# A change to a kernel

A Trainium2 kernel in raw Bass. Each change is traced through the code before it is run; then its result is given, and at the end why.

## The inputs

The reference program's inputs, by name, type and shape:

~~~text
L0_attn_x: float32 [4, 1024, 128]
L0_attn_qkv_w: float32 [128, 16, 192]
L0_attn_qkv_b: float32 [16, 192]
L0_attn_out_w: float32 [16, 64, 128]
L0_attn_out_b: float32 [128]
L0_ffn_w_gate: int32 [384, 128]
L0_ffn_w_up: int32 [384, 128]
L0_ffn_w_down: int32 [128, 384]
L1_attn_ln_w: float32 [128]
L1_attn_ln_b: float32 [128]
L1_attn_w_slow: float32 [128, 3088]
L1_attn_w_out: float32 [1024, 128]
L1_ffn_Wg: float32 [128, 8]
L1_ffn_W1: float32 [8, 128, 256]
L1_ffn_b1: float32 [8, 256]
L1_ffn_W2: float32 [8, 256, 128]
L1_ffn_b2: float32 [8, 128]
~~~

## The kernel

This version passes the check below. Parts that the changes do not touch are left out, as marked.

~~~python
import math
from contextlib import ExitStack
import concourse.bass as bass
from concourse import mybir
F32 = mybir.dt.float32
F32R = mybir.dt.float32r
BF16 = mybir.dt.bfloat16
I32 = mybir.dt.int32
ALU = mybir.AluOpType
ACT = mybir.ActivationFunctionType
AX = mybir.AxisListType
P = 128
E = 128
B, S = 4, 1024
ROWS = S // P
H, D = 16, 64
PAIRS = H // 2
HID = 384
NHID = HID // P
X, XH, NXB = 8, 256, 2
TOP = 2
QG = 2
GB = ROWS // QG
EPS = 1e-5
SCALE = D ** -0.5
INT_SCALE = 1.0 / 127.0
MASKED = -0.7 * 3.4028234663852886e38
COLUMNS = 2 * PAIRS + X * NXB + 2
def block_kernel(nc, x, qkv_w, qkv_b, out_w, out_b, w_gate, w_up, w_down, ln_w, ln_b, w_slow, w_out,
                 Wg, W1, b1, W2, b2, out):
    top = ExitStack()
    with top:
        def sem(name):
            return top.enter_context(nc.semaphore(name))
# ... lines 35 to 38 left out
        pair = [psum("pair0", [P, 1024]), psum("pair1", [P, 1024])]
        flip = [psum("flip0", [P, 512]), psum("flip1", [P, 512])]
        accum = psum("accum", [P, 512])
        misc = psum("misc", [P, 512])
        x1 = sbuf("x1", [P, B, ROWS, E])
        ident = sbuf("ident", [P, P])
        columns = sbuf("columns", [P, COLUMNS])
        minus_half = sbuf("minus_half", [P, ROWS])
        eps = sbuf("eps", [P, ROWS])
# ... lines 48 to 66 left out
STEP_ROWS = (7,), (6, 0), (5, 1), (4, 2), (3,)
LAST = len(STEP_ROWS) - 1
LAST_BANK = 0
ROW_ORDER = (2, 1, 0, 3), (0, 1, 2, 3)
FLIP_BANK = {(3, 1, 0): 1, (3, 0, 0): 0, (3, 0, 1): 0, (3, 1, 1): 1, (4, 1, 0): 0, (0, 0, 1): 1, (0, 1, 1): 0, (0, 0, 0): 0, (4, 0, 0): 1, (1, 0, 0): 0, (0, 1, 0): 1, (1, 1, 0): 1, (1, 1, 1): 0, (2, 1, 0): 1, (1, 0, 1): 0, (2, 0, 0): 0, (2, 1, 1): 1, (2, 0, 1): 0}
def step_of(row):
    return next(s for s, rows in enumerate(STEP_ROWS) if row in rows)
def place_of(row):
    rows = STEP_ROWS[step_of(row)]
# ... lines 76 to 85 left out
    def __init__(self, order, last=()):
        self.order, self.at, n = order, {}, 0
# ... lines 88 to 92 left out
        self.met = 0
# ... lines 94 to 102 left out
        self.order, self.at, self.met = order, {key: n + 1 for n, key in enumerate(order)}, 0
# ... lines 104 to 108 left out
def layer0(block, sem, sbuf, kept, early, shared, b2_sb, x, qkv_w, qkv_b, out_w, out_b, w_gate, w_up, w_down, ln_w, ln_b, w_slow, w_out, Wg, b1, late):
    nrm, hat, nrm_T, h_T, score, score_T, U, one_col, earlier, var1, neg1, rstd1, shift1, small, e_buf, qs = early
    xn, w_qk, xnT, qk_sb = shared
    pair, flips, accum, misc, x1, ident, columns, minus_half, eps = kept
# ... lines 113 to 144 left out
    ], last=EARLY)
# ... lines 146 to 160 left out
    with ctx:
# ... lines 162 to 164 left out
        stage = sb("stage", [COLUMNS, P])
# ... lines 166 to 169 left out
        gate_T, up_T, down_T = sb("gate_T", [P, HID]), sb("up_T", [P, HID]), sb("down_T", [P, HID])
        stats = sb("stats", [P, ROWS, 6])
        mv = sb("mv", [P, B, ROWS, 2])
        rstd = sb("rstd", [P, B, ROWS])
        v_sb = sb("v_sb", [P, 2, ROWS, 4 * D])
        neg_max = sb("neg_max", [P, 2, ROWS, 2])
        row_sum = sb("row_sum", [P, 2, ROWS, 2])
        recip = sb("recip", [P, 2, ROWS, 2])
        probs = sb("probs", [P, 2, 2, S])
        probs_last = sb("probs_last", [P, 2, 512])
        slots = sb("slots", [P, (2 * ROWS + 1) * 512])
        slots_last = sb("slots_last", [P, 2, GB, P])
# ... lines 182 to 187 stand in the diff
        x_loaded = [sem(f"x{b}_loaded") for b in range(B)]
# ... lines 189 to 195 stand in the diff
        branch_ready, ffn_added = sem("branch_ready"), sem("ffn_added")
        scores_ready, max_ready, probs_ready = sem("scores_ready"), sem("max_ready"), sem("probs_ready")
        flipped, flip_kept = [sem("flipped0"), sem("flipped1")], [sem("flip0_kept"), sem("flip1_kept")]
# ... lines 199 to 203 left out
        ones_made, u_cleared, score_cleared = sem("ones_made"), sem("u_cleared"), sem("score_cleared")
        earlier_step, earlier_made, b2_cleared = sem("earlier_step"), sem("earlier_made"), sem("b2_cleared")
# ... lines 206 to 211 stand in the diff
            at = ROWS * 512 * h + 512 * GB * f
            col = P * (STEP_ROWS[step][0] - GB)
            return slots[:, at:at + GB * 512].rearrange("p (k q) -> p k q", q=512)[:, :, col:col + P]
        def done(u):
# ... lines 216 to 222 stand in the diff
            sp.dma_start(raw[:, 2, :], w_down).then_inc(ints_loaded, 16)
            for c in range(2):
                sp.dma_start(stage[c * PAIRS:(c + 1) * PAIRS, :].rearrange("n (h d) -> n h d", h=2),
                             qkvb_v[c]).then_inc(stage_loaded, 16)
            sp.dma_start(stage[2 * PAIRS:2 * PAIRS + X * NXB, :], b1.rearrange("x (j p) -> (x j) p", p=P)).then_inc(stage_loaded, 16)
            sp.dma_start(stage[COLUMNS - 2:COLUMNS - 1, :], ln_w.unsqueeze(0)).then_inc(stage_loaded, 16)
            sp.dma_start(stage[COLUMNS - 1:COLUMNS, :], ln_b.unsqueeze(0)).then_inc(stage_loaded, 16)
            for b in range(1, B):
                sp.dma_start(x1[:, b, :, :], x_v[b]).then_inc(x_loaded[b], 16)
            sp.dma_start(outb_bc[:], out_b.unsqueeze(0).broadcast_to([P, E])).then_inc(small_loaded, 16)
            for c in range(2):
                sp.dma_start(w_qk[:, c, :].rearrange("p (h d) -> p h d", h=H), qkv_v[c]).then_inc(qk_loaded, 16)
            sp.dma_start(w_v[:].rearrange("p (h d) -> p h d", h=H), qkv_v[2]).then_inc(v_loaded, 16)
            sp.dma_start(bv_bc[:].rearrange("p (h d) -> p h d", h=H),
                         qkv_b[:, 2 * D:3 * D].unsqueeze(0).broadcast_to([P, H, D])).then_inc(v_loaded, 16)
            sp.dma_start(outw_sb[:], out_w.rearrange("(n h) d e -> (h d) n e", h=2)).then_inc(outw_loaded, 16)
            slow_v = w_slow.rearrange("e (h f) -> e h f", h=H)
            for c in range(3):
                sp.dma_start(slow_sb[:, c, :].rearrange("p (h d) -> p h d", h=H),
                             slow_v[:, :, c * D:(c + 1) * D]).then_inc(late_loaded, 16)
            sp.dma_start(beta_w[:].unsqueeze(2), slow_v[:, :, 3 * D:3 * D + 1],
                         allow_slow_non_contiguous=True).then_inc(late_loaded, 16)
            sp.dma_start(wout_sb[:], w_out.rearrange("(n p) e -> p n e", p=P)).then_inc(late_loaded, 16)
            sp.dma_start(wg_sb[:], Wg).then_inc(late_loaded, 16)
        @block.gpsimd
        def _(pool):
            pool.memset(ident[:], 0.0).then_inc(const_step, 1)
            pool.wait_ge(const_step, 1)
            pool.affine_select(out=ident[:], in_=ident[:], compare_op=ALU.not_equal, fill=1.0, base=0,
                               pattern=[[-1, P]], channel_multiplier=1).then_inc(ident_made, 1)
            pool.memset(minus_half[:], -0.5).then_inc(const_step, 1)
            pool.memset(mask[:], 0.0).then_inc(const_step, 1)
# ... lines 255 to 270 stand in the diff
                add_bias(b - 1)
            add_bias(B - 1)
# ... lines 273 to 279 left out
            def second_deviation(b):
                var, two = var1[:, b, :, 1], rstd1[:, :, b, :]
                pool.wait_ge(second_var, 2 * (b + 1))
                pool.tensor_tensor(two[:, 0, :], var, eps[:], ALU.add)
                pool.tensor_scalar(two[:, 1, :], var, 1.0 + EPS, EPS * EPS, ALU.mult, ALU.add)
                pool.tensor_scalar(neg1[:, b, :], var1[:, b, :, 0], -1.0, None, ALU.mult).then_inc(second_step, 1)
                pool.wait_ge(second_step, 2 * b + 1)
                pool.tensor_tensor(two, two, minus_half[:].unsqueeze(1).broadcast_to([P, 2, ROWS]), ALU.pow).then_inc(second_step, 1)
                pool.wait_ge(second_step, 2 * b + 2)
                pool.tensor_tensor(shift1[:, :, b, :], two, neg1[:, b, :].unsqueeze(1).broadcast_to([P, 2, ROWS]),
                                   ALU.mult).then_inc(second_rstd, 1)
            def scale(u, row, h):
# ... lines 292 to 295 left out
                part = probs_last[:, h, :] if step_of(row) == LAST else probs[:, h, step_of(row) % 2, lo:hi]
                pool.wait_ge(recip_ready, recips_at(u, row))
                pool.tensor_scalar(part, part, recip[:, u % 2, row, h:h + 1], 0.0, ALU.mult, ALU.add).then_inc(scaled, 1)
# ... lines 299 to 321 left out
        def _(act):
# ... lines 323 to 332 left out
            def keep_first(key):
                n = P * (B - 1)
                act.wait_ge(misc_made, misc_at(UNITS, *key))
                if key == EARLY[0]:
                    act.activation(nrm_T[:, 0:n], misc[:, 0:n], ACT.Copy).then_inc(misc_kept, 1)
                else:
                    act.activation(h_T[:, 0:n], misc[:, 0:n], ACT.Identity, bias=columns[:, COLUMNS - 1:COLUMNS],
                                   scale=columns[:, COLUMNS - 2:COLUMNS - 1]).then_inc(misc_kept, 1)
            def keep_part(u, c, half):
# ... lines 342 to 345 left out
                act.wait_ge(misc_made, misc_at(u, "qk", c, half))
                bias = (bq8, bk)[c][:, u % PAIRS:u % PAIRS + 1]
                act.activation(qk_sb[:, u % 2, c, 512 * half:512 * (half + 1)], misc[:], ACT.Identity, bias=bias,
                               scale=(SCALE, 1.0)[c]).then_inc(misc_kept, 1)
            def softmax(u, row, h):
# ... lines 351 to 356 left out
                if step == LAST:
                    dst, before, owner = probs_last[:, h, :], LAST, u - 1
                else:
                    dst = probs[:, h, step % 2, lo:hi]
# ... lines 361 to 367 left out
            def keep_att(u, g):
# ... lines 369 to 373 left out
                act.activation(att_T[:, g, :], accum[:], ACT.Copy).then_inc(att_kept, 1)
            def first_norms():
                n = at_of(0)
                act.wait_ge(second_rstd, B - 1)
                for k, dst in enumerate((nrm, hat)):
                    for s in range(B - 1):
                        last = act.activation(dst[:, s, :], x1[:, s, n, :], ACT.Identity, bias=shift1[:, k, s, n:n + 1],
                                              scale=rstd1[:, k, s, n:n + 1])
# ... lines 382 to 416 left out
            def keep_xnT(b):
                act.wait_ge(xn_flipped, 2 * b + 2)
                act.activation(xnT[:, b, 512:1024], flips[1][:], ACT.Copy).then_inc(xnT_act, 1)
            def silu(b, j):
                act.wait_ge(gate_ready, b * NHID + j + 1)
# ... lines 422 to 428 stand in the diff
            silu(0, 2)
            silu(1, 0)
            silu(1, 1)
            keep_xnT(2)
            silu(1, 2)
            act.wait_ge(bq_scaled, 1)
            silu(2, 0)
            silu(2, 1)
            keep_xnT(3)
# ... lines 438 to 446 left out
        def _(dve):
# ... lines 448 to 457 left out
            def keep_first(key):
                n = P * (B - 1)
                dve.wait_ge(misc_made, misc_at(UNITS, *key))
                if key == EARLY[0]:
                    dve.tensor_copy(nrm_T[:, 0:n], misc[:, 0:n]).then_inc(misc_kept, 1)
                else:
                    dve.tensor_scalar(h_T[:, 0:n], misc[:, 0:n], columns[:, COLUMNS - 2:COLUMNS - 1], columns[:, COLUMNS - 1:COLUMNS],
                                      ALU.mult, ALU.add).then_inc(misc_kept, 1)
            def keep_part(u, c, half):
# ... lines 467 to 470 left out
                dve.wait_ge(misc_made, misc_at(u, "qk", c, half))
                bias = (bq8, bk)[c][:, u % PAIRS:u % PAIRS + 1]
                dve.tensor_scalar(qk_sb[:, u % 2, c, 512 * half:512 * (half + 1)], misc[:], (SCALE, 1.0)[c], bias,
                                  ALU.mult, ALU.add).then_inc(misc_kept, 1)
            def cover(u, row, h):
# ... lines 476 to 480 left out
                dve.tensor_tensor(pair[h][:, hi - P:hi], pair[h][:, hi - P:hi], mask[:], ALU.add).then_inc(covered, 1)
# ... lines 482 to 490 left out
            def keep_values(u, i):
# ... lines 492 to 496 left out
                dve.tensor_tensor(v_sb[:, w % 2, 2 * c:2 * c + 2, :], misc[:].rearrange("p (r d) -> p r d", r=2),
                                  bv_bc[:, n * 2 * D:(n + 2) * 2 * D].unsqueeze(1).broadcast_to([P, 2, 4 * D]),
                                  ALU.add).then_inc(misc_kept, 1)
# ... lines 500 to 505 left out
            def keep_att(u, g):
# ... lines 507 to 511 left out
                dve.tensor_copy(att_T[:, g, :], accum[:]).then_inc(att_kept, 1)
# ... lines 513 to 524 left out
            def add_part(u, g):
# ... lines 526 to 530 left out
                rows = x1[:, u // PAIRS, GB * g:GB * (g + 1), :]
                dve.tensor_tensor(rows, misc[:].rearrange("p (r e) -> p r e", r=GB), rows, ALU.add).then_inc(misc_kept, 1)
# ... lines 533 to 537 left out
            def unit(u):
# ... lines 539 to 543 left out
                cover(u, 7, 0)
                cover(u, 7, 1)
                invert(u - 1, 3)
# ... lines 547 to 553 stand in the diff
                maximum(u, 0, 0)
                cover(u, 6, 0)
                invert(u, 7)
                maximum(u, 6, 0)
                cover(u, 6, 1)
# ... lines 559 to 564 stand in the diff
                invert(u, 6)
                cover(u, 1, 0)
                cover(u, 1, 1)
# ... lines 568 to 570 left out
                maximum(u, 5, 0)
                keep_values(u + 1, 1)
                cover(u, 5, 1)
# ... lines 574 to 579 stand in the diff
                cover(u, 2, 1)
                cover(u, 4, 0)
                maximum(u, 2, 1)
# ... lines 583 to 591 left out
                cover(u, 3, 0)
                maximum(u, 3, 0)
                cover(u, 3, 1)
# ... lines 595 to 609 stand in the diff
                    dve.wait_ge(xn_flipped, 2 * (b - 1))
                for r in range(ROWS):
                    last = dve.tensor_scalar(xn[:, b % 2, r, :], x1[:, b, r, :], mv[:, b, r, 0:1], rstd[:, b, r:r + 1],
                                             ALU.subtract, ALU.mult)
                last.then_inc(xn_ready, 1)
            def keep_xnT(b):
                dve.wait_ge(xn_flipped, 2 * b + 1)
                dve.tensor_copy(xnT[:, b, 0:512], flips[0][:]).then_inc(xnT_dve, 1)
# ... lines 618 to 648 stand in the diff
            statistics(2)
            norm(2)
            multiply(1, 0)
            add_branch(0)
            multiply(1, 1)
            keep_xnT(2)
            multiply(1, 2)
            dve.wait_ge(v_loaded, 32)
            dve.wait_ge(bq_scaled, 1)
            statistics(3)
            norm(3)
            multiply(2, 0)
            keep_part(0, 0, 1)
            add_branch(1)
            multiply(2, 1)
            keep_part(0, 1, 0)
            keep_xnT(3)
            multiply(2, 2)
# ... lines 667 to 673 stand in the diff
                unit(u)
# ... lines 675 to 693 stand in the diff
            def hidden(b, j):
                n = b * NHID + j
                for h, w_T in enumerate((gate_T, up_T)):
                    if h == 0 and n:
# ... lines 698 to 716 stand in the diff
                pe.wait_ge(misc_kept, use - 1)
                pe.wait_ge(first_normed, 2)
                for s in range(B - 1):
                    last = pe.transpose(misc[:, P * s:P * (s + 1)], src[:, s, :], ident[:])
                last.then_inc(misc_made, 1)
            def project(u, c, half):
                if u == UNITS and ("qk", c, half) in EARLY:
                    flip_first(("qk", c, half), (nrm, hat)[EARLY.index(("qk", c, half))])
                if done(u):
                    return
                use = misc_at(u, "qk", c, half)
                misc_at.meet(u, "qk", c, half)
# ... lines 729 to 731 left out
                pe.matmul(misc[:], lhsT=w_qk[:, c, P * n:P * (n + 1)], rhs=xnT[:, u // PAIRS, 512 * half:512 * (half + 1)],
# ... lines 733 to 746 left out
            def score(u, step, bank):
# ... lines 748 to 750 left out
                if step == 0:
                    pe.wait_ge(misc_kept, max(misc_at(u, "qk", c, half) for c in range(2) for half in range(2)))
# ... lines 753 to 758 left out
                rows = [r for r in STEP_ROWS[step] if bank in banks_of(r)]
                for r in rows:
                    lo, hi = place_of(r)
                    a, z = max(lo, 512 * bank), min(hi, 512 * (bank + 1))
                    heads = [(h, slice(D * h, D * (h + 1))) for h in range(2)]
                    for h, part in heads:
                        last = pe.matmul(pair[h][:, a:z], lhsT=q[part, P * r:P * (r + 1)], rhs=k[part, a - lo:z - lo],
                                         start=True, stop=True)
                last.then_inc(scores_ready, 1)
            def flip(u, step, h, f, bank):
# ... lines 769 to 771 left out
                rows = [r for r in STEP_ROWS[step] if step == LAST or (place_of(r)[0] < 512 * (f + 1) and place_of(r)[1] > 512 * f)]
                pe.wait_ge(scaled, max(scaled_at(u, r, h) for r in rows))
                use = flips_at[bank](u, step, h, f)
# ... lines 775 to 781 stand in the diff
                last.then_inc(flipped[bank], 1)
            def weigh_high(u, lo, hi):
                if done(u):
                    return
                if lo == 0:
# ... lines 787 to 792 stand in the diff
                        uses = [flips_at[bank](u, *key) for key in FLIP_BANK if key[0] != LAST and key[2] == f and FLIP_BANK[key] == bank]
                        pe.wait_ge(flip_kept[bank], max(uses))
                    for k in range(max(lo, GB * f), min(hi, GB * (f + 1))):
                        at = P * max(0, k - GB)
                        for h in range(2):
                            base = 512 * (ROWS * h + k)
                            last = pe.matmul(accum[D * h:D * (h + 1), at:512], lhsT=values_of(u, k, h),
                                             rhs=slots[:, base + at:base + 512], start=k == 0, stop=k == ROWS - 1)
                        if k in (GB - 1, ROWS - 1):
# ... lines 802 to 828 left out
            def values_of(u, k, h):
                at = 2 * D * (u % 2) + D * h
                return v_sb[:, u // 2 % 2, k, at:at + D]
            def join(u, g):
# ... lines 833 to 839 left out
                for r in range(GB):
                    at = P * ROW_ORDER[g].index(r)
                    last = pe.matmul(misc[:, P * r:P * (r + 1)], lhsT=att_T[:, g, at:at + P], rhs=outw_sb[:, u % PAIRS, :],
                                     start=True, stop=True)
                last.then_inc(misc_made, 1)
            def unit(u):
# ... lines 846 to 855 stand in the diff
                project(u + 1, 1, 0)
# ... lines 857 to 862 stand in the diff
                project_values(u + 1, 0)
                score(u, 2, 1)
                score(u, 2, 0)
                flip(u, 0, 0, 0, 0)
                flip(u - 1, 4, 0, 0, 1)
                project_values(u + 1, 1)
# ... lines 869 to 874 stand in the diff
                flip(u, 1, 1, 0, 1)
                flip(u, 1, 1, 1, 0)
# ... lines 877 to 881 left out
                flip(u, 2, 1, 1, 1)
                join(u - 1, 0)
# ... lines 884 to 892 stand in the diff
            hidden(0, 2)
            pe.wait_ge(xnT_dve, 2)
            pe.wait_ge(xnT_act, 2)
            hidden(1, 0)
            branch(0)
# ... lines 898 to 902 left out
            pe.wait_ge(xnT_dve, 3)
            pe.wait_ge(xnT_act, 3)
            hidden(2, 0)
            project(0, 0, 1)
            branch(1)
# ... lines 908 to 911 left out
            project_values(0, 0)
            pe.wait_ge(xnT_dve, 4)
# ... lines 914 to 927 stand in the diff
                      (misc_made, max(misc_at(UNITS - 1, "qk", c, half) for c in range(2) for half in range(2))))
        last_out = max(misc_at(UNITS - 1, "o", g) for g in range(2))
# ... lines 930 to 1033 left out
def layer1(block, sem, sbuf, kept, early, shared, ended, W1, W2, b2_sb, b2, late, out):
    pair, flip, accum, misc, x1, ident, columns, minus_half, eps = kept
    slow_sb, beta_w, wout_sb, wg_sb, late_loaded = late
    nrm, hat, nrm_T, h_T, score, score_T, U, one_col, earlier, var1, neg1, rstd1, shift1, small, e_buf, qs = early
# ... lines 1038 to 1045 left out
[
# ... lines 1047 to 1164 left out
    with ctx:
        def sb(name, shape, dt=F32):
            return sbuf(name, shape, dt, ctx)
        xn, w_qk, ks, qk_sb = shared
# ... lines 1169 to 1183 left out
        at = [0]
# ... lines 1185 to 1240 left out
        def _(sp):
            sp.wait_ge(*xn_over)
            sp.dma_start(w1_sb, W1.rearrange("x e h -> e x h")).then_inc(experts_loaded, 16)
            sp.wait_ge(*w_qk_over)
            sp.dma_start(w2_sb, W2.rearrange("x (j p) e -> p x j e", p=P)).then_inc(experts_loaded, 16)
            sp.wait_ge(b2_cleared, 1)
            sp.dma_start(b2_sb[0:X, :], b2).then_inc(experts_loaded, 16)
            for t in range(ROWS):
                for k, use in latest(given, t, [("expert", e) for e in range(X)] + [("join",)]):
                    sp.wait_ge(place_kept[k], use)
                sp.dma_start(out_v[at_of(t)], rows_of(t)).then_inc(stored, 16)
            sp.wait_ge(stored, 16 * ROWS)
        @block.gpsimd
        def _(pool):
            def deviation(g):
                n = 2 * (B - 1) + g + 1
                lo = GB * GROUPS[g]
                var, two = var1[:, B - 1, lo:lo + GB, 1], rstd1[:, :, B - 1, lo:lo + GB]
                pool.wait_ge(second_var, n)
                pool.tensor_tensor(two[:, 0, :], var, eps[:, 0:GB], ALU.add)
                pool.tensor_scalar(two[:, 1, :], var, 1.0 + EPS, EPS * EPS, ALU.mult, ALU.add)
                pool.tensor_scalar(neg1[:, B - 1, lo:lo + GB], var1[:, B - 1, lo:lo + GB, 0], -1.0, None, ALU.mult).then_inc(second_step, 1)
                pool.wait_ge(second_step, 2 * (B + g) - 1)
                pool.tensor_tensor(two, two, minus_half[:, 0:GB].unsqueeze(1).broadcast_to([P, 2, GB]), ALU.pow).then_inc(second_step, 1)
                pool.wait_ge(second_step, 2 * (B + g))
                pool.tensor_tensor(shift1[:, :, B - 1, lo:lo + GB], two,
                                   neg1[:, B - 1, lo:lo + GB].unsqueeze(1).broadcast_to([P, 2, GB]), ALU.mult).then_inc(second_rstd, 1)
            def residual(t):
                pool.wait_ge(nrm_ready, t + 1)
                pool.wait_ge(hat_ready, t + 1)
                pool.tensor_tensor(rows_of(t), nrm[:], rows_of(t), ALU.add).then_inc(resid_ready, 1)
# ... lines 1272 to 1276 left out
            def key_products(t, s):
# ... lines 1278 to 1281 left out
                pool.tensor_tensor(prod[s % 2][:, 0:s, :], ks[:, 0:s, :], ks[:, s:s + 1, :].broadcast_to([P, s, HD]),
                                   ALU.mult).then_inc(prod_ready, 1)
            def query_products(t, s):
# ... lines 1285 to 1288 left out
                pool.tensor_tensor(prod[s % 2][:, s:2 * s + 1, :], ks[:, 0:s + 1, :],
                                   qs[:, s % 2:s % 2 + 1, :].broadcast_to([P, s + 1, HD]), ALU.mult).then_inc(prod_ready, 1)
# ... lines 1291 to 1295 left out
            def row2(t):
# ... lines 1297 to 1300 left out
                pool.tensor_tensor(terms[0][:].rearrange("p s (h d) -> p (s h) d", h=H),
                                   vs[:, 0:3, :].rearrange("p s (h d) -> p (s h) d", h=H),
                                   M_2[:].rearrange("p s h -> p (s h)").unsqueeze(2).broadcast_to([P, 3 * H, D]),
                                   ALU.mult).then_inc(terms_ready[2], 1)
            def row3_high(t):
# ... lines 1306 to 1309 left out
                pool.tensor_tensor(terms[1][:, HIGH:B, :].rearrange("p s (h d) -> p (s h) d", h=H),
                                   vs[:, HIGH:B, :].rearrange("p s (h d) -> p (s h) d", h=H),
                                   M_3[:].rearrange("p s h -> p (s h)").unsqueeze(2).broadcast_to([P, (B - HIGH) * H, D]),
                                   ALU.mult).then_inc(high_ready, 1)
            def sums(t, r):
# ... lines 1315 to 1317 left out
                rows = terms[r % 2]
# ... lines 1319 to 1427 left out
        def _(act):
            def keep_nrm(t):
# ... lines 1430 to 1434 left out
                act.activation(nrm_T[:, P * (B - 1) * (t == 0):], places[k][:, P * (B - 1) * (t == 0):], ACT.Copy).then_inc(place_kept[k], 1)
            def keep_hat(t):
# ... lines 1437 to 1441 left out
                act.activation(h_T[:, P * (B - 1) * (t == 0):], places[k][:, P * (B - 1) * (t == 0):], ACT.Identity, bias=lnb_col, scale=lnw_col).then_inc(place_kept[k], 1)
            def keep_small(t):
# ... lines 1444 to 1448 left out
                act.activation(small[:], places[k][:, 0:B * (H + X)], ACT.Copy).then_inc(place_kept[k], 1)
            def keep_scores(t):
# ... lines 1451 to 1454 left out
                act.activation(score_T[:], places[k][:], ACT.Copy).then_inc(place_kept[k], 1)
            def keep_row(t, r, j):
# ... lines 1457 to 1460 left out
                act.activation(outs_T[:, r, PAIRS // 2 * j:PAIRS // 2 * (j + 1), :].rearrange("p n q -> p (n q)"), places[k][:], ACT.Copy).then_inc(place_kept[k], 1)
# ... lines 1462 to 1469 left out
            def keep_values(t, s):
# ... lines 1471 to 1475 left out
                act.activation(vs[:, s, :], places[k][:], ACT.Copy).then_inc(place_kept[k], 1)
            def norm(t):
                act.wait_ge(second_rstd, B + t // GB)
                if t:
                    k, use = made(t - 1, "nrm")
                    act.wait_ge(place_made[k], use)
                    act.wait_ge(resid_ready, t)
                for s in range(B) if t else (B - 1,):
                    last = act.activation(nrm[:, s, :], row_of(t, s), ACT.Identity, bias=shift1[:, 0, s, at_of(t):at_of(t) + 1],
                                          scale=rstd1[:, 0, s, at_of(t):at_of(t) + 1])
                last.then_inc(nrm_ready, 1)
            def second_norm(t):
                act.wait_ge(second_rstd, B + t // GB)
# ... lines 1489 to 1491 left out
                for s in range(B) if t else (B - 1,):
                    last = act.activation(hat[:, s, :], row_of(t, s), ACT.Identity, bias=shift1[:, 1, s, at_of(t):at_of(t) + 1],
                                          scale=rstd1[:, 1, s, at_of(t):at_of(t) + 1])
                last.then_inc(hat_ready, 1)
            def betas(t):
# ... lines 1497 to 1500 left out
                act.activation(sig[:, 0, :], small[:, 0:B * H], ACT.Relu, scale=-1.0).then_inc(beta_low, 1)
                act.activation(sig[:, 1, :], small[:, 0:B * H], ACT.Abs).then_inc(beta_low, 1)
                act.wait_ge(beta_low, 3 * t + 2)
                act.activation(sig[:], sig[:], ACT.Exp, scale=-1.0).then_inc(beta_low, 1)
# ... lines 1505 to 1509 left out
            def exps(t, s, c):
# ... lines 1511 to 1516 left out
                act.activation(e_buf[:, c, :], places[k][:], ACT.Relu, scale=-1.0).then_inc(low_ready, 1)
                act.wait_ge(low_ready, exps_at(t, s, c))
                act.activation(e_buf[:, c, :], e_buf[:, c, :], ACT.Exp, scale=-1.0).then_inc(e_ready, 1)
# ... lines 1520 to 1872 left out
        def _(dve):
# ... lines 1874 to 1894 left out
            def keep_hat(t):
# ... lines 1896 to 1900 left out
                dve.tensor_scalar(h_T[:, P * (B - 1) * (t == 0):], places[k][:, P * (B - 1) * (t == 0):], lnw_col, lnb_col, ALU.mult, ALU.add).then_inc(place_kept[k], 1)
# ... lines 1902 to 1938 left out
            def keep(t, s, c):
                if c:
                    dst = ks[:, s, :]
                    if t:
                        dve.wait_ge(prod_ready, products_of(t - 1, range(s, B)))
                else:
                    dst = qs[:, s % 2, :]
# ... lines 1946 to 1985 left out
            def mixing(t, r):
# ... lines 1987 to 2002 left out
                src = mixed[:, 0:n, :] if r else tmp[:, 0, 0:1, :]
# ... lines 2004 to 2343 left out
        def _(pe):
# ... lines 2345 to 2439 left out
            def join(t, r):
# ... lines 2441 to 2447 left out
                dst = places[k][:, P * r:P * (r + 1)]
# ... lines 2449 to 2885 left out
~~~

## The check

Each version is built for the chip and then run in the instruction-level simulator with its race detector on. The run must end, and the outputs must be finite and agree with the reference within bounds. A version can fail by a data race, a semaphore race, a deadlock, NaN or inf, wrong values, a read of memory that it has not written, or a refusal by the build. The simulator fills memory that was never written with NaN and refuses most reads of bytes that still belong to an earlier tile.

## Change 1, to the kernel above

~~~diff
--- before.py
+++ after.py
@@ -182,6 +182,7 @@
         att_T = sb("att_T", [P, 2, 512])
         act_gate = sb("act_gate", [P, S])
         hid_T = slots[:, 0:2 * NHID * S].rearrange("p (c j s) -> p c j s", c=2, j=NHID)
+        hid_last = e_buf[:, 0, :], e_buf[:, 1, :], qs[:, 0, :]
         raw_flat = probs[:].rearrange("p a b s -> p (a b s)")
         raw = raw_flat[:, 0:3 * HID].bitcast(I32).rearrange("p (w n) -> p w n", w=3)
         raw_f = raw_flat[:, 3 * HID:6 * HID].rearrange("p (w n) -> p w n", w=3)
@@ -189,7 +190,9 @@
         ints_loaded, small_loaded, stage_loaded = sem("ints_loaded"), sem("small_loaded"), sem("stage_loaded")
         qk_loaded, v_loaded, outw_loaded = sem("qk_loaded"), sem("v_loaded"), sem("outw_loaded")
         covered, ident_made, mask_made, const_step = sem("covered"), sem("ident_made"), sem("mask_made"), sem("const_step")
-        ints_scaled, setup_flipped, setup_copied, bq_scaled = sem("ints_scaled"), sem("setup_flipped"), sem("setup_copied"), sem("bq_scaled")
+        ints_scaled, setup_flipped, bq_scaled = sem("ints_scaled"), sem("setup_flipped"), sem("bq_scaled")
+        weights_kept, columns_kept = sem("weights_kept"), sem("columns_kept")
+        var_first, rstd_first, xn_first = sem("var_first"), sem("rstd_first"), sem("xn_first")
         dve_step, var_ready, pool_step, rstd_ready = sem("dve_step"), sem("var_ready"), sem("pool_step"), sem("rstd_ready")
         xn_ready, xob_ready, xn_flipped, xnT_dve, xnT_act = sem("xn_ready"), sem("xob_ready"), sem("xn_flipped"), sem("xnT_dve"), sem("xnT_act")
         gate_ready, up_ready, silu_ready, hid_kept = sem("gate_ready"), sem("up_ready"), sem("silu_ready"), sem("hid_kept")
@@ -206,6 +209,8 @@
         x_v = x.rearrange("b (r p) e -> b p r e", p=P)
         qkv_v = qkv_w.rearrange("e h (c d) -> c e h d", c=3)
         qkvb_v = qkv_b.rearrange("(n h) (c d) -> c n h d", h=2, c=3)
+        def hidden_of(b, j):
+            return hid_last[j] if b == B - 1 else hid_T[:, b % 2, j, :]
         def slot_rows(step, h, f):
             if step == LAST:
                 return slots_last[:, h, :, :]
@@ -216,7 +221,8 @@
             return not 0 <= u < UNITS
         @block.sync
         def _(sp):
-            sp.dma_start(x1[:, 0, :, :], x_v[0]).then_inc(x_loaded[0], 16)
+            for f in range(2):
+                sp.dma_start(x1[:, 0, GB * f:GB * (f + 1), :], x_v[0][:, GB * f:GB * (f + 1), :]).then_inc(x_loaded[0], 16)
             for w, src in enumerate((w_gate, w_up)):
                 sp.dma_start(raw[:, w, :].rearrange("p (j e) -> p j e", j=NHID),
                              src.rearrange("(j p) e -> p j e", p=P)).then_inc(ints_loaded, 16)
@@ -255,16 +261,24 @@
             pool.wait_ge(const_step, 3)
             pool.affine_select(out=mask[:], in_=mask[:], compare_op=ALU.is_ge, fill=MASKED, base=0,
                                pattern=[[-1, P]], channel_multiplier=1).then_inc(mask_made, 1)
+            def first_deviation(f):
+                part = slice(GB * f, GB * (f + 1))
+                pool.wait_ge((var_first, var_ready)[f], 1)
+                pool.tensor_tensor(rstd[:, 0, part], mv[:, 0, part, 1], eps[:, part], ALU.add).then_inc(pool_step, 1)
+                pool.wait_ge(pool_step, f + 1)
+                pool.tensor_tensor(rstd[:, 0, part], rstd[:, 0, part], minus_half[:, part], ALU.pow
+                                   ).then_inc((rstd_first, rstd_ready)[f], 1)
             def deviation(b):
                 pool.wait_ge(var_ready, b + 1)
                 pool.tensor_tensor(rstd[:, b, :], mv[:, b, :, 1], eps[:], ALU.add).then_inc(pool_step, 1)
-                pool.wait_ge(pool_step, b + 1)
+                pool.wait_ge(pool_step, b + 2)
                 pool.tensor_tensor(rstd[:, b, :], rstd[:, b, :], minus_half[:], ALU.pow).then_inc(rstd_ready, 1)
             def add_bias(b):
                 pool.wait_ge(xn_ready, min(b + 2, B))
                 pool.tensor_tensor(x1[:, b, :, :], x1[:, b, :, :],
                                    outb_bc[:].unsqueeze(1).broadcast_to([P, ROWS, E]), ALU.add).then_inc(xob_ready, 1)
-            deviation(0)
+            first_deviation(0)
+            first_deviation(1)
             pool.wait_ge(small_loaded, 16)
             for b in range(1, B):
                 deviation(b)
@@ -422,7 +436,14 @@
                 if b or j:
                     act.wait_ge(hid_kept, b * NHID + j)
                 act.activation(act_gate[:], pair[0][:], ACT.Silu).then_inc(silu_ready, 1)
+            act.wait_ge(ints_loaded, 48)
+            act.activation(raw_f, raw, ACT.Copy, scale=INT_SCALE).then_inc(ints_scaled, 1)
+            act.wait_ge(setup_flipped, 1)
+            act.activation(gate_T[:], accum[:, 0:HID], ACT.Copy).then_inc(weights_kept, 1)
+            act.activation(up_T[:], misc[:, 0:HID], ACT.Copy).then_inc(weights_kept, 1)
             keep_xnT(0)
+            act.wait_ge(setup_flipped, 2)
+            act.activation(down_T[:], pair[1][:, 0:HID], ACT.Copy).then_inc(weights_kept, 1)
             silu(0, 0)
             silu(0, 1)
             keep_xnT(1)
@@ -547,7 +568,7 @@
                 maximum(u, 7, 1)
                 maximum(u, 7, 0)
                 if u == 0:
-                    add_branch(B - 1)
+                    add_branch(B - 2)
                 keep_flip(u - 1, 3, 0, 1, 0)
                 keep_part(u + 1, 1, 0)
                 cover(u, 0, 0)
@@ -559,6 +580,8 @@
                 cover(u, 0, 1)
                 maximum(u, 0, 1)
                 maximum(u, 6, 1)
+                if u == 0:
+                    add_branch(B - 1, (0,))
                 keep_att(u - 1, 1)
                 invert(u, 0)
                 keep_values(u + 1, 0)
@@ -574,6 +597,8 @@
                 maximum(u, 5, 1)
                 keep_flip(u, 1, 0, 0, 0)
                 invert(u, 1)
+                if u == 0:
+                    add_branch(B - 1, (1,))
                 keep_flip(u, 0, 1, 0, 1)
                 cover(u, 4, 1)
                 invert(u, 5)
@@ -595,15 +620,30 @@
                 maximum(u, 3, 1)
             def statistics(b):
                 dve.wait_ge(x_loaded[b], 16)
-                if b:
-                    dve.wait_ge(var_ready, b)
+                dve.wait_ge(var_ready, b)
                 for r in range(ROWS):
                     last = dve.bn_stats(stats[:, r, :], x1[:, b, r, :])
                 last.then_inc(dve_step, 1)
-                dve.wait_ge(dve_step, b + 1)
+                dve.wait_ge(dve_step, b + 2)
                 for r in range(ROWS):
                     last = dve.bn_aggr(mv[:, b, r, :], stats[:, r, :])
                 last.then_inc(var_ready, 1)
+            def first_half(f):
+                rows = range(GB * f, GB * (f + 1))
+                dve.wait_ge(x_loaded[0], 16 * (f + 1))
+                for r in rows:
+                    last = dve.bn_stats(stats[:, r, :], x1[:, 0, r, :])
+                last.then_inc(dve_step, 1)
+                dve.wait_ge(dve_step, f + 1)
+                for r in rows:
+                    last = dve.bn_aggr(mv[:, 0, r, :], stats[:, r, :])
+                last.then_inc((var_first, var_ready)[f], 1)
+            def first_norm(f):
+                dve.wait_ge((rstd_first, rstd_ready)[f], 1)
+                for r in range(GB * f, GB * (f + 1)):
+                    last = dve.tensor_scalar(xn[:, 0, r, :], x1[:, 0, r, :], mv[:, 0, r, 0:1], rstd[:, 0, r:r + 1],
+                                             ALU.subtract, ALU.mult)
+                last.then_inc((xn_first, xn_ready)[f], 1)
             def norm(b):
                 dve.wait_ge(rstd_ready, b + 1)
                 if b >= 2:
@@ -618,31 +658,28 @@
             def multiply(b, j):
                 dve.wait_ge(silu_ready, b * NHID + j + 1)
                 dve.wait_ge(up_ready, b * NHID + j + 1)
-                if b >= 2:
-                    dve.wait_ge(branch_ready, 2 * (b - 1))
-                dve.tensor_tensor(hid_T[:, b % 2, j, :], pair[1][:], act_gate[:], ALU.mult).then_inc(hid_kept, 1)
-            def add_branch(b):
+                if b == 2:
+                    dve.wait_ge(branch_ready, 2)
+                dve.tensor_tensor(hidden_of(b, j), pair[1][:], act_gate[:], ALU.mult).then_inc(hid_kept, 1)
+            def add_branch(b, halves=(0, 1)):
                 dve.wait_ge(xob_ready, b + 1)
-                for f in range(2):
+                for f in halves:
                     dve.wait_ge(branch_ready, 2 * b + f + 1)
-                    rows = x1[:, b, GB * f:GB * (f + 1), :]
-                    dve.tensor_tensor(rows, flips[f][:].rearrange("p (r e) -> p r e", r=GB), rows, ALU.add).then_inc(ffn_added, 1)
+                    rows, src = x1[:, b, GB * f:GB * (f + 1), :], accum if b == B - 1 else flips[f]
+                    dve.tensor_tensor(rows, src[:].rearrange("p (r e) -> p r e", r=GB), rows, ALU.add).then_inc(ffn_added, 1)
             dve.memset(eps[:], EPS)
-            statistics(0)
-            dve.wait_ge(ints_loaded, 48)
-            dve.tensor_scalar(raw_f, raw, INT_SCALE, None, ALU.mult).then_inc(ints_scaled, 1)
-            norm(0)
-            dve.wait_ge(setup_flipped, 1)
-            dve.tensor_copy(gate_T[:], pair[0][:, 0:HID]).then_inc(setup_copied, 1)
-            dve.tensor_copy(up_T[:], pair[0][:, HID:2 * HID]).then_inc(setup_copied, 1)
-            dve.tensor_copy(down_T[:], pair[1][:, 0:HID]).then_inc(setup_copied, 1)
-            dve.tensor_copy(columns[:], pair[1][:, 512:512 + COLUMNS]).then_inc(setup_copied, 1)
-            dve.wait_ge(setup_copied, 4)
+            first_half(0)
+            first_half(1)
+            first_norm(0)
+            first_norm(1)
+            keep_xnT(0)
+            dve.wait_ge(setup_flipped, 2)
+            dve.tensor_copy(columns[:], pair[1][:, 512:512 + COLUMNS]).then_inc(columns_kept, 1)
+            dve.wait_ge(columns_kept, 1)
             dve.tensor_scalar(bq8, bq8, SCALE, None, ALU.mult).then_inc(bq_scaled, 1)
-            keep_xnT(0)
             statistics(1)
+            multiply(0, 0)
             norm(1)
-            multiply(0, 0)
             multiply(0, 1)
             keep_xnT(1)
             multiply(0, 2)
@@ -667,7 +704,6 @@
             keep_values(0, 0)
             multiply(3, 0)
             keep_values(0, 1)
-            add_branch(2)
             multiply(3, 1)
             multiply(3, 2)
             for u in range(UNITS + 1):
@@ -675,19 +711,25 @@
         @block.tensor
         def _(pe):
             pe.wait_ge(ident_made, 1)
+            for _ in range(20):
+                pe.matmul(flips[1][:, 0:P], lhsT=ident[:], rhs=ident[:], start=True, stop=True)
             pe.wait_ge(ints_scaled, 1)
+            for w, dst in enumerate((accum, misc)):
+                for j in range(NHID):
+                    last = pe.transpose(dst[:, P * j:P * (j + 1)], raw_f[:, w, j * P:(j + 1) * P], ident[:])
+            last.then_inc(setup_flipped, 1)
             pe.wait_ge(stage_loaded, 16 * 5)
-            for w in range(2):
-                for j in range(NHID):
-                    pe.transpose(pair[0][:, w * HID + j * P:w * HID + (j + 1) * P], raw_f[:, w, j * P:(j + 1) * P], ident[:])
             for j in range(NHID):
                 pe.transpose(pair[1][:, j * P:(j + 1) * P], raw_f[:, 2, j * P:(j + 1) * P], ident[:])
             pe.transpose(pair[1][:, 512:512 + COLUMNS], stage[:], ident[0:COLUMNS, 0:COLUMNS]).then_inc(setup_flipped, 1)
             def flip_xn(b):
-                pe.wait_ge(xn_ready, b + 1)
+                if b:
+                    pe.wait_ge(xn_ready, b + 1)
                 if b >= 2:
                     pe.wait_ge(ffn_added, 2 * (b - 1))
                 for f in range(2):
+                    if b == 0:
+                        pe.wait_ge((xn_first, xn_ready)[f], 1)
                     for r in range(GB):
                         last = pe.transpose(flips[f][:, P * r:P * (r + 1)], xn[:, b % 2, GB * f + r, :], ident[:])
                     last.then_inc(xn_flipped, 1)
@@ -698,19 +740,29 @@
                         pe.wait_ge(silu_ready, n)
                     elif h and n:
                         pe.wait_ge(hid_kept, n)
+                    elif h:
+                        pe.wait_ge(weights_kept, 3)
+                        pe.wait_ge(columns_kept, 1)
+                    else:
+                        pe.wait_ge(weights_kept, 1)
                     for half in range(2):
+                        if h == 0 and n == 0:
+                            pe.wait_ge((xnT_dve, xnT_act)[half], 1)
                         last = pe.matmul(pair[h][:, 512 * half:512 * (half + 1)], lhsT=w_T[:, P * j:P * (j + 1)],
                                          rhs=xnT[:, b, 512 * half:512 * (half + 1)], start=True, stop=True)
                     last.then_inc((gate_ready, up_ready)[h], 1)
-            def branch(b):
+            def branch(b, halves=(0, 1)):
                 pe.wait_ge(hid_kept, (b + 1) * NHID)
-                for r in range(ROWS):
-                    dst = flips[r // GB][:, P * (r % GB):P * (r % GB + 1)]
-                    for j in range(NHID):
-                        last = pe.matmul(dst, lhsT=hid_T[:, b % 2, j, P * r:P * (r + 1)], rhs=down_T[:, P * j:P * (j + 1)],
-                                         start=j == 0, stop=j == NHID - 1)
-                    if r % GB == GB - 1:
-                        last.then_inc(branch_ready, 1)
+                for f in halves:
+                    if b == B - 1 and f:
+                        pe.wait_ge(ffn_added, 2 * b + f)
+                    dst = accum if b == B - 1 else flips[f]
+                    for r in range(GB):
+                        at = P * (GB * f + r)
+                        for j in range(NHID):
+                            last = pe.matmul(dst[:, P * r:P * (r + 1)], lhsT=hidden_of(b, j)[:, at:at + P], rhs=down_T[:, P * j:P * (j + 1)],
+                                             start=j == 0, stop=j == NHID - 1)
+                    last.then_inc(branch_ready, 1)
             def flip_first(key, src):
                 use = misc_at(UNITS, *key)
                 misc_at.meet(UNITS, *key)
@@ -775,7 +827,7 @@
                 if use > 1:
                     pe.wait_ge(flip_kept[bank], use - 1)
                 else:
-                    pe.wait_ge(ffn_added, 2 * B)
+                    pe.wait_ge(ffn_added, 2 * (B - 1))
                 src = probs_last[:, h, :] if step == LAST else probs[:, h, step % 2, 512 * f:512 * (f + 1)]
                 for k in range(GB):
                     last = pe.transpose(flips[bank][:, P * k:P * (k + 1)], src[:, P * k:P * (k + 1)], ident[:])
@@ -787,6 +839,8 @@
                     use = accum_at(u, 1)
                     if use > 1:
                         pe.wait_ge(att_kept, use - 1)
+                    else:
+                        pe.wait_ge(ffn_added, 2 * B)
                 for f in range(lo // GB, (hi - 1) // GB + 1):
                     pe.wait_ge(misc_kept, max(misc_at(u - u % 2 + f, "v", i) for i in range(2)))
                     for bank in range(2):
@@ -846,10 +900,13 @@
                 project(u + 1, 0, 1)
                 flip(u - 1, 3, 1, 0, 1)
                 flip(u - 1, 3, 0, 0, 0)
+                if u == 0:
+                    pe.wait_ge(silu_ready, B * NHID)
+                    pe.wait_ge(hid_kept, B * NHID)
                 score(u, 0, 1)
                 score(u, 0, 0)
                 if u == 0:
-                    branch(B - 1)
+                    branch(B - 2)
                 weigh_high(u - 1, 0, 2)
                 flip(u - 1, 3, 0, 1, 0)
                 flip(u - 1, 3, 1, 1, 1)
@@ -857,6 +914,8 @@
                 flip(u - 1, 4, 1, 0, 0)
                 score(u, 1, 1)
                 score(u, 1, 0)
+                if u == 0:
+                    branch(B - 1, (0,))
                 weigh_high(u - 1, 2, 8)
                 flip(u, 0, 0, 1, 1)
                 flip(u, 0, 1, 1, 0)
@@ -869,6 +928,8 @@
                 flip(u, 1, 0, 0, 0)
                 flip(u, 0, 1, 0, 1)
                 project(u + 1, 1, 1)
+                if u == 0:
+                    branch(B - 1, (1,))
                 weigh_first(u - 1)
                 score(u, 3, 1)
                 score(u, 3, 0)
@@ -884,9 +945,6 @@
                 score(u, 4, 0)
                 flip(u, 2, 0, 1, 0)
             flip_xn(0)
-            pe.wait_ge(setup_copied, 4)
-            pe.wait_ge(xnT_dve, 1)
-            pe.wait_ge(xnT_act, 1)
             hidden(0, 0)
             hidden(0, 1)
             flip_xn(1)
@@ -914,14 +972,11 @@
             pe.wait_ge(xnT_act, 4)
             hidden(3, 0)
             project_values(0, 1)
-            branch(2)
             project(0, 1, 1)
             hidden(3, 1)
             project(0, 0, 0)
             hidden(3, 2)
             pe.wait_ge(outw_loaded, 16)
-            pe.wait_ge(silu_ready, B * NHID)
-            pe.wait_ge(hid_kept, B * NHID)
             for u in range(UNITS + 1):
                 unit(u)
         first_over = (ones_made, u_cleared, score_cleared, earlier_made, b2_cleared, (xn_flipped, 2 * B),
~~~

### Trace

1. Inventory, in the diff's order.
- `hid_last` names `e_buf[:,0]`, `e_buf[:,1]` and `qs[:,0]`.
- `setup_copied` gives way to `weights_kept` and `columns_kept`; `var_first`, `rstd_first` and `xn_first` are new.
- `hidden_of` selects the hidden buffer.
- The x1 batch 0 load becomes two DMAs, both on `x_loaded[0]`.
- Pool: `first_deviation(f)`; `pool_step` targets shift by one.
- ACT: integer scaling and the gate, up and down copies, from accum, misc and pair[1].
- DVE units: `add_branch(2)`, then `add_branch(3)` in halves.
- DVE setup: `first_half`, `first_norm`, shifted `dve_step`, a new `multiply` guard, and accum as source for b=3.
- PE setup: 20 warm-up matmuls into flips[1], setup transposes into accum and misc, `flip_xn(0)` split.
- PE: waits inside `hidden`, `branch` by halves, `flip` waits for 6, `weigh_high` waits for 8, `branch` calls and the end-of-hidden waits moved into unit 0.

2. Does `hid_last` have the right shape? `b == B - 1` writes [P,1024] products into it. Layer 1 multiplies `qs[:, s % 2:s % 2 + 1, :]` broadcast to `HD` columns. Its `vs[:, s, :]`, split as (h d) with H=16 and D=64, shows HD=1024. `e_buf[:, c, :]` is filled from a whole place. Its declaration and dtype are left out, so size and type there are unproved. The PE reads in `branch(3)` come after `hid_kept` ≥ 12, so the three products are written before they are read. Layer 1's overwrites come long after unit 0; their exact waits are partly left out.

3. The batch 0 load. SP issues f=0 for rows 0..3 and f=1 for rows 4..7, each with `.then_inc(x_loaded[0], 16)`. No wait stands between them, so both are in flight. DVE runs `dve.wait_ge(x_loaded[0], 16 * (f + 1))`. For f=0 the target is 16, while the total is 32. Can a value of 16 come from anything but the first DMA's full completion? The Trainium skill's DMA page says each engine posts its own +1 as its share lands, that completion is not FIFO per issuing engine, and that with two DMAs in flight on one semaphore a lower multiple can be reached by a mixture. Both APs have 128 partitions, so k=16 each. Ten engines finishing DMA 0 and six of those also finishing DMA 1 make 16 while six engines' partitions of rows 0..3 are absent. `bn_stats(stats[:, r, :], x1[:, 0, r, :])` for r=0 would then read unwritten bytes.

4. Does something else order that read? Before it DVE has only `dve.memset(eps[:], EPS)`. SP has no wait between the two issues, and being on one queue does not make a count of 16 mean that the first DMA has completed. The f=1 wait for 32 is sound, but it comes after the first reads. Other printed multi-DMA counts wait for their totals: `ints_loaded` 48, `stage_loaded` 80, `v_loaded` 32. Batches 1..3 keep one semaphore each. Nothing closes this suspicion: the wait at 16 can be met by increments of different DMAs.

5. Statistics counts. `dve_step` is 1 and 2 for the halves, then 3 for `statistics(1)`, which waits b+2=3; for b=3 it is 5 and 5. `pool_step` is 1, 2, then 3 for `deviation(1)`, and 5 for b=3. `var_first` and `var_ready` each reach 1 after their own half. `norm(1)` needs `rstd_ready` 2, which is the first half-pair's one plus `deviation(1)`. `xn_ready` is 1 after `first_norm(1)` and 2 after `norm(1)`, as `add_bias(0)` expects. These agree.

6. Setup in PSUM. The gate transposes go to accum columns 0:384 and up to misc 0:384, then `setup_flipped` 1. ACT copies both. Down and columns go to the two banks of pair[1], then `setup_flipped` 2. Is pair[1] overwritten early? Its first `hidden` write follows `weights_kept` 3 and `columns_kept` 1. Gate matmuls wait `weights_kept` 1, the gate copy being ACT's first increment. `raw_f` is complete through `ints_scaled`. ACT reading int32 and writing fp32 in SBUF is an ordinary converting activation.

7. Flips in setup. Warm-up reads ident after `ident_made` and writes flips[1]; the transposes over it are on the same PE queue, which the skill says writes PSUM in issue order. `flip_xn(0)` waits `xn_first` and then `xn_ready`. `hidden(0,0)` waits `xnT_dve` 1 and `xnT_act` 1 before its halves, so `flip_xn(1)` overwrites nothing unread. Is there a cycle? DVE needs `setup_flipped` 2, PE's work before that needs only ACT and SP, and `multiply(0,0)` ahead of `norm(1)` needs only `hidden(0,0)`. No circle forms.

8. Hidden buffers. b=2 rewrites `hid_T[:,0]` after `branch_ready` 2, the end of `branch(0)`. b=3 writes the new buffers, so `hid_T[:,1]` needs no guard. `slots` holds `hid_T[:,0]` until `branch(2)`, which PE issues before the first flip of unit 0, whose kept copy is what overwrites slots.

9. Unit 0. Before `score(0,0,1)` PE waits `silu_ready` 12 and `hid_kept` 12, covering both pairs. `branch(2)` fills flips; `add_branch(2)` makes `ffn_added` 6, and the first flips wait `2 * (B - 1)` = 6. `branch(3,(0,))` writes accum; DVE makes 7; `branch(3,(1,))` waits 2*3+1=7; DVE makes 8; `weigh_high(0,...)` waits 8 at its first accum use. Before the last half PE needs `project(1,1,1)`, whose preceding misc values are kept by `keep_values(u + 1, 1)`, earlier on DVE than `add_branch(B - 1, (1,))`. The printed order holds no cycle, though some flip-keeping lines are left out.

10. Weighing. The rearrangement of banks, buffers and counts holds in the printed lines; `e_buf`'s declaration stays open. The fault is the first new consumer wait: `x_loaded[0]` ≥ 16 with two unordered 16-count DMAs feeding it. It is met at the kernel's start, and its nature is a wait that different increments can satisfy, with the x1 read race as its consequence. The forecast is a semaphore race report, with some room for a detector that takes the two DMAs of one queue as ordered.

Verdict before the run: it fails with a semaphore race (chance of passing: 23 in 100).

### Result

The version failed with a semaphore race.

~~~text
SemaphoreRace: DVE (I-4693) waits for semaphore $101 x0_loaded >= 16, which can be met by SP (I-52) (incremented it to 16) and also by SP (I-53) (incremented it to 32): on hardware the wait may pass after either.
~~~

## Trying a fix

Step 3 found it. The message's `x0_loaded` ($101) is `x_loaded[0]`: DVE waits for 16, while SP's I-52 and I-53 both raise it. The f=0 half needs its own semaphore; a wait for 32, or between the loads, would undo the split.

~~~diff
--- before.py
+++ after.py
@@ -188,4 +188,5 @@
         raw_f = raw_flat[:, 3 * HID:6 * HID].rearrange("p (w n) -> p w n", w=3)
         x_loaded = [sem(f"x{b}_loaded") for b in range(B)]
+        x0_first = sem("x0_first")
         ints_loaded, small_loaded, stage_loaded = sem("ints_loaded"), sem("small_loaded"), sem("stage_loaded")
         qk_loaded, v_loaded, outw_loaded = sem("qk_loaded"), sem("v_loaded"), sem("outw_loaded")
@@ -223,5 +224,5 @@
         def _(sp):
             for f in range(2):
-                sp.dma_start(x1[:, 0, GB * f:GB * (f + 1), :], x_v[0][:, GB * f:GB * (f + 1), :]).then_inc(x_loaded[0], 16)
+                sp.dma_start(x1[:, 0, GB * f:GB * (f + 1), :], x_v[0][:, GB * f:GB * (f + 1), :]).then_inc((x0_first, x_loaded[0])[f], 16)
             for w, src in enumerate((w_gate, w_up)):
                 sp.dma_start(raw[:, w, :].rearrange("p (j e) -> p j e", j=NHID),
@@ -631,5 +632,5 @@
             def first_half(f):
                 rows = range(GB * f, GB * (f + 1))
-                dve.wait_ge(x_loaded[0], 16 * (f + 1))
+                dve.wait_ge((x0_first, x_loaded[0])[f], 16)
                 for r in rows:
                     last = dve.bn_stats(stats[:, r, :], x1[:, 0, r, :])
~~~

Each half now has one DMA, one semaphore and one wait for its full 16, so no other increment can meet either wait. DVE passes both waits before it releases `xn_ready`, which covers the later users of x1 batch 0. The patch costs one more semaphore. The larger risk is a second fault the first one hid, most likely around `e_buf` and `qs` as hidden buffers or the moved waits of unit 0, whose surroundings are partly left out. Chance of passing: 77 in 100.

The patched version passed the check.

The run confirms that a semaphore for each half ends the reported race, and no second fault appeared; the patched version was not run on a chip. The patch cures the fault, keeps both loads in flight and costs one semaphore. The cause's "or between the loads, would undo the split" is false of the wait between the loads: it would keep the two halves and the early wait, and give up the overlap of their loads; SP would also issue its later loads after that wait.

## Why change 1 failed

The rule is from the Trainium skill's DMA page: only the full increment of one DMA shows that its data has landed. Before the change one DMA fed `x_loaded[0]`, and `statistics(0)` waited for its full 16. A chip could be harmed too, because `bn_stats` could read partitions of rows 0..3 that have not arrived; the page reports stale partitions in such a case on trn2. For this kernel that is not run.

The trace in hindsight. The trace's forecast was right, and steps 3 and 4 decided it.

Step 7 is false where it says "PE's work before that needs only ACT and SP". The PE block also begins with `pe.wait_ge(ident_made, 1)`, which Pool increments. Pool makes ident first, so the absence of a cycle stands. The same step says that `multiply(0,0)` "needs only `hidden(0,0)`", but it also waits `silu_ready`, which ACT increments in `silu(0, 0)`. In the printed lines ACT reaches that after its weight copies, the last of which waits for `setup_flipped` 2, and after `keep_xnT(0)`, which waits for `flip_xn(0)`. Neither needs `multiply(0,0)`, so this closes no cycle either.

Step 2 left the declaration of `e_buf` open, and steps 2 and 9 rest partly on left-out lines. The failure message does not settle them. The patched version keeps those lines, so the check accepts them; nothing more is shown about a chip. The trace named no second fault, and the run showed none.

To carry over. When one DMA is split into pieces that are waited for separately, check that each piece in flight has its own semaphore. A wait for 16 on a semaphore that two unordered DMAs increment proves neither has landed.
